# A change to a kernel

A Trainium2 kernel in raw Bass. Each change is traced through the code before it is run; then its result is given, and at the end why.

## The inputs

The reference program's inputs, by name, type and shape:

~~~text
x: float32 [10000, 512]
src: int32 [2500]
dst: int32 [2500]
L0_gnn_W_self: float32 [3, 512, 512]
L0_gnn_W_neigh: float32 [3, 512, 512]
L0_gnn_b: float32 [3, 512]
L0_mix_Wq: float32 [512, 512]
L0_mix_bq: float32 [512]
L0_mix_Wk: float32 [512, 512]
L0_mix_bk: float32 [512]
L0_mix_Wv: float32 [512, 512]
L0_mix_bv: float32 [512]
L0_mix_Wp: float32 [512, 512]
L0_mix_bp: float32 [512]
L0_mix_gamma_q: float32 [1]
L0_mix_beta_q: float32 [1]
L0_mix_gamma_k: float32 [1]
L0_mix_beta_k: float32 [1]
L0_mix_qG1: float32 [64, 64]
L0_mix_qG2: float32 [64, 64]
L0_mix_kG1: float32 [64, 64]
L0_mix_kG2: float32 [64, 64]
L0_ffn_Wg: float32 [512, 8]
L0_ffn_W1: float32 [8, 512, 32]
L0_ffn_b1: float32 [8, 32]
L0_ffn_W2: float32 [8, 32, 512]
L0_ffn_b2: float32 [8, 512]
~~~

## The kernel

This version passes the check below. Parts that the changes do not touch are left out, as marked.

~~~python
from contextlib import ExitStack
import numpy as np
import concourse.bass as bass
from concourse import mybir
F32 = mybir.dt.float32
F32R = mybir.dt.float32r
I32 = mybir.dt.int32
U32 = mybir.dt.uint32
ACT = mybir.ActivationFunctionType
ALU = mybir.AluOpType
AX = mybir.AxisListType
P = 128
PT = 125
J = 4
GT = PT * J
PA = 112
D = 512
# ... lines 18 to 27 left out
def need(eng, sem, value):
    if isinstance(value, int) and value <= 0:
        return
    eng.wait_ge(sem, value)
def alone(eng, waited):
    eng.sem_inc(waited, 1)
def tile_steps(eng, body, first, end, groups, peeled=2):
# ... lines 35 to 47 left out
def rows_of(dram, g, j0, j1):
    v = dram.rearrange("(q j) d -> q j d", j=J)
    for a, b in ((0, PA), (PA, PT)):
        yield slice(a, b), v[bass.ds(g * PT + a, b - a), j0:j1, :]
# ... lines 52 to 60 left out
class Pass:
    def __init__(self, nc, name):
        self.nc, self.name, self.ctx, self.sems = nc, name, ExitStack(), []
    def __enter__(self):
        self.ctx.__enter__()
        self.ctx.enter_context(self.nc.allow_non_contiguous_dma(reason="a few thousand words of indices and biases"))
        self.pool_waited, self.dve_waited, self.sp_waited = (self.sem(n) for n in ("pool_waited", "dve_waited", "sp_waited"))
# ... lines 68 to 72 left out
    def sb(self, name, shape, dt=F32):
        return self.ctx.enter_context(self.nc.sbuf_tensor(f"{self.name}_{name}", shape, dt))
    def ps(self, name, shape=(P, 512), dt=F32):
        return self.ctx.enter_context(self.nc.psum_tensor(f"{self.name}_{name}", list(shape), dt))
    def sem(self, name):
        self.sems.append(self.nc.alloc_semaphore(f"{self.name}_{name}"))
        return self.sems[-1]
    def block(self):
        return self.ctx.enter_context(self.nc.Block())
class Weights:
# ... lines 83 to 94 left out
    def split_hi(self, act, i):
        act.wait_ge(self.loaded[i % 2], 16 * (i // 2 + 1))
        act.activation(self.hi[i][:, :, :], self.raw[i % 2][:, :, :], ACT.Identity, scale=self.scales[i]).then_inc(self.hi_done, 1)
    def split_lo(self, dve, i):
        dve.wait_ge(self.hi_done, i + 1)
        dve.scalar_tensor_tensor(self.lo[i][:, :, :], self.raw[i % 2][:, :, :], self.scales[i],
                                 self.hi[i][:, :, :].bitcast(F32), ALU.mult, ALU.subtract).then_inc(self.lo_done, 1)
    def split_chunk_hi(self, act, c):
        act.wait_ge(self.loaded[0], 16)
        act.activation(self.hi[0][:, c, :], self.raw[0][:, c, :], ACT.Copy).then_inc(self.hi_done, 1)
    def split_chunk_lo(self, dve, c):
        dve.wait_ge(self.hi_done, c + 1)
        dve.tensor_tensor(self.lo[0][:, c, :], self.raw[0][:, c, :], self.hi[0][:, c, :].bitcast(F32), ALU.subtract).then_inc(self.lo_done, 1)
# ... lines 108 to 126 left out
def build_pass_a(nc, k, arg, N, E, acc):
    G = N // GT
    assert E // PT == G
    with Pass(nc, "a") as w:
# ... lines 131 to 150 left out
        rank, below, rank_i = w.sb("rank", [PT, 1]), w.sb("below", [PT, 1]), w.sb("rank_i", [PT, 1], I32)
        absent, no_dst = w.sb("absent", [PT, N // PT], I32), w.sb("no_dst", [1, 2])
# ... lines 153 to 197 left out
        def _(sp):
# ... lines 199 to 211 left out
            sp.dma_start(k.drow[0:PT, 0:E].bitcast(I32), arg["dst"].rearrange("(o e) -> o e", o=1).partition_broadcast(PT)).then_inc(edges_in, 16)
            sp.dma_start(k.edge_dst[:, :].bitcast(I32), arg["dst"].rearrange("(t p) -> p t", p=PT)).then_inc(edges_in, 16)
            sp.dma_start(k.edge_src[:, :].bitcast(I32), arg["src"].rearrange("(t p) -> p t", p=PT)).then_inc(edges_in, 16)
            sp.wait_ge(filled, 2)
            sp.dma_start(k.slot_map[0:N, :].rearrange("(p q) o -> p (q o)", p=PT), absent[:, :]).then_inc(fills_out, 16)
# ... lines 217 to 221 left out
            def body(g):
                sp.wait_ge(xn_done, J * (g + 1))
                alone(sp, w.sp_waited)
                if not is_last(g):
                    load_group(sp, x, arg["x"], g + 1, x_in)
                for i in range(2):
                    store_pair(sp, k.hs[0], xn, g, 2 * i, xn_out)
                for i in range(2):
                    sp.wait_ge(p1_done, J * g + 2 * i + 2)
                    alone(sp, w.sp_waited)
                    store_pair(sp, k.ps[0], pout, g, 2 * i, p_out[i])
                for i in range(2):
                    sp.wait_ge(phi_done, 2 * J * g + J + 2 * i + 2)
                    alone(sp, w.sp_waited)
                    store_pair(sp, k.phi_q, phq, g, 2 * i, q_out[i])
# ... lines 237 to 244 left out
        def _(pool):
# ... lines 246 to 250 left out
            def rstds(g):
                pool.wait_ge(aggr, J * (g + 1))
                alone(pool, w.pool_waited)
# ... lines 254 to 256 left out
            def body(g):
                for j in range(J):
                    pool.wait_ge(xn_done, J * g + j + 1)
                    need(pool, acc_done, J * (g - 1) + j + 1)
                    alone(pool, w.pool_waited)
                    pool.tensor_copy(xs[0][:, j, :], xn[:, j, :]).then_inc(xs_hi, 1)
                    pool.wait_ge(xs_hi, J * g + j + 1)
                    pool.tensor_tensor(xs[1][:, j, :], xn[:, j, :], xs[0][:, j, :].bitcast(F32), ALU.subtract).then_inc(xs_lo, 1)
                if not is_last(g):
                    rstds(g + 1)
                for j in range(J):
                    pool.wait_ge(phi_done, 2 * J * g + j + 1)
                    need(pool, acc_done, J * (g - 1) + j + 1)
                    alone(pool, w.pool_waited)
                    pool.tensor_copy(ph[0][:, j, :], phk[:, j % 2, :]).then_inc(ph_hi, 1)
                    pool.wait_ge(ph_hi, J * g + j + 1)
                    pool.tensor_tensor(ph[1][:, j, :], phk[:, j % 2, :], ph[0][:, j, :].bitcast(F32), ALU.subtract).then_inc(ph_lo, 1)
                    need(pool, kacc_done, J * g + j)
                    pool.tensor_tensor(k.kacc[:, :], k.kacc[:, :], phk[:, j % 2, :], ALU.add).then_inc(kacc_done, 1)
                pool.wait_ge(edge_ready, 4 * (g + 1))
                alone(pool, w.pool_waited)
                at = bass.IndirectOffsetOnAxis(ap=rank_i[:, :], axis=0)
                pool.indirect_dma_start(out=k.edges_sorted[:, :], out_offset=at, in_=k.edge[:, :], in_offset=None).then_inc(scattered, 16)
                pool.indirect_dma_start(out=k.dst_sorted[:, :], out_offset=at, in_=k.edge[:, 1:2], in_offset=None).then_inc(scattered, 16)
# ... lines 281 to 348 left out
        def _(act):
            def turn(g):
                for j in range(J):
                    act.wait_ge(t_full, J * g + j + 1)
                    act.activation(xt[0][:, :, j * PT:(j + 1) * PT], ring[j][:, 0:GT].rearrange("p (c t) -> p c t", c=C),
                                   ACT.Copy).then_inc(t_hi, 1)
# ... lines 355 to 358 left out
            def sketch(g, q):
# ... lines 360 to 370 left out
                for j in range(J):
                    for b in range(2):
# ... lines 373 to 375 left out
                        act.activation(gz[:, b, :].rearrange("p (a r) -> p a r", a=2),
                                       ring[n][0:PT, :].rearrange("p (a m r) -> p a m r", a=2, m=2)[:, :, 0, :],
                                       ACT.Copy).then_inc(gz_done, 1)
# ... lines 379 to 381 left out
            def body(g):
                if isinstance(g, int) and g == 0:
                    wt.split_hi(act, WS)
                project(g, 0, k_full, k_hi)
                if isinstance(g, int) and g == 0:
                    act.wait_ge(g_in, 128)
                    act.activation(g_hi[:, :, :], g_raw[:, :, :], ACT.Copy).then_inc(g_hi_done, 1)
                    wt.split_hi(act, WQ)
                for j in range(J):
                    act.wait_ge(p1_full, J * g + j + 1)
                    if j % 2 == 0:
                        need(act, p_out[j // 2], 32 * g)
                    act.activation(pout[:, j, :], ring[j][0:PT, :], ACT.Copy).then_inc(p1_done, 1)
                sketch(g, 0)
                project(g, 1, q_full, q_hi)
                if not is_last(g):
                    turn(g + 1)
                sketch(g, 1)
            act.wait_ge(small_in, 96)
            wt.split_hi(act, WK)
# ... lines 402 to 405 left out
        def _(dve):
            def norm(g):
                dve.wait_ge(x_in, 32 * (g + 1))
                for j in range(J):
                    dve.bn_stats(stat[:, j, :], x[:, j, :]).then_inc(stats, 1)
                    if j:
                        dve.wait_ge(stats, J * g + j)
                        alone(dve, w.dve_waited)
                        dve.bn_aggr(mv[:, j - 1, :], stat[:, j - 1, :]).then_inc(aggr, 1)
                dve.wait_ge(stats, J * (g + 1))
                alone(dve, w.dve_waited)
                dve.bn_aggr(mv[:, J - 1, :], stat[:, J - 1, :]).then_inc(aggr, 1)
                dve.wait_ge(rstd_done, g + 1)
                need(dve, xn_out, 64 * g)
                need(dve, xs_lo, J * g)
                need(dve, t_hi, J * g)
                for j in range(J):
                    dve.tensor_scalar(xn[:, j, :], x[:, j, :], mv[:, j, 0:1], rstd[:, j:j + 1], ALU.subtract, ALU.mult).then_inc(xn_done, 1)
            def turn(g):
                for j in range(J):
                    dve.wait_ge(t_hi, J * g + j + 1)
                    dve.tensor_tensor(xt[1][:, :, j * PT:(j + 1) * PT], ring[j][:, 0:GT].rearrange("p (c t) -> p c t", c=C),
                                      xt[0][:, :, j * PT:(j + 1) * PT].bitcast(F32), ALU.subtract).then_inc(t_done, 1)
            def project(g, i, hi_done, done):
                for m in range(C):
                    dve.wait_ge(hi_done, C * g + m + 1)
                    dve.scalar_tensor_tensor(zt[1][:, m, :], ring[m][:, 0:GT], zb[:, i, m:m + 1], zt[0][:, m, :].bitcast(F32),
                                             ALU.add, ALU.subtract).then_inc(done, 1)
            def sketch(g, q):
                for j in range(J):
                    at = sketch_at(g, q, j)
                    for b in range(2):
                        n = (2 * j + b) % 4
                        dve.wait_ge(gz_done, 2 * at + b + 1)
                        if b == 0:
                            need(dve, phi_done, at - 1)
                        dve.tensor_tensor(half[:, j % 2, b * 2 * P:(b + 1) * 2 * P].rearrange("p (a r) -> p a r", a=2),
                                          ring[n][0:PT, :].rearrange("p (a m r) -> p a m r", a=2, m=2)[:, :, 1, :],
                                          gz[:, b, :].rearrange("p (a r) -> p a r", a=2), ALU.mult).then_inc(half_done, 1)
            def rank_edges(g):
                d, low, half_row = k.edge_dst[:, bass.ds(g, 1)], k.edge_low[:, bass.ds(g, 1)], E // 2
                done = 6 * g
                for i in range(4):
                    need(dve, counted, done + i)
                    dve.tensor_scalar(hit[:, :], k.drow[0:PT, (i % 2) * half_row:(i % 2 + 1) * half_row], (d, low)[i // 2], 0.0,
                                      ALU.is_lt, ALU.add, accum_out=count[:, i:i + 1]).then_inc(counted, 1)
                own = k.drow[0:PT, bass.ds(g * PT, PT)]
                dve.wait_ge(counted, done + 4)
                dve.scalar_tensor_tensor(hit[:, 0:PT], own, d, k.earlier[:, :], ALU.is_equal, ALU.mult,
                                         accum_out=count[:, 4:5]).then_inc(counted, 1)
                dve.wait_ge(counted, done + 5)
                dve.tensor_scalar(own, own, -0.5, None, ALU.add).then_inc(counted, 1)
                need(dve, scattered, 32 * g)
                dve.scalar_tensor_tensor(rank[:, :], count[:, 0:1], count[:, 1:2], count[:, 4:5], ALU.add, ALU.add).then_inc(edge_step, 1)
                dve.scalar_tensor_tensor(below[:, :], count[:, 2:3], -1.0, count[:, 3:4], ALU.add, ALU.add).then_inc(edge_step, 1)
                dve.tensor_copy(k.edge[:, 0:1], k.edge_src[:, bass.ds(g, 1)]).then_inc(edge_ready, 1)
                dve.tensor_copy(k.edge[:, 1:2], d).then_inc(edge_ready, 1)
                dve.wait_ge(edge_step, 2 * g + 2)
                dve.tensor_tensor(k.edge[:, 2:3], rank[:, :], below[:, :], ALU.subtract).then_inc(edge_ready, 1)
                dve.tensor_copy(rank_i[:, :], rank[:, :]).then_inc(edge_ready, 1)
            def body(g):
                if isinstance(g, int) and g == 0:
                    wt.split_lo(dve, WS)
                project(g, 0, k_hi, k_done)
                if isinstance(g, int) and g == 0:
                    dve.wait_ge(g_hi_done, 1)
                    dve.tensor_tensor(g_lo[:, :, :], g_raw[:, :, :], g_hi[:, :, :].bitcast(F32), ALU.subtract).then_inc(g_lo_done, 1)
                    wt.split_lo(dve, WQ)
                if not is_last(g):
                    norm(g + 1)
                sketch(g, 0)
                project(g, 1, q_hi, q_done)
                if isinstance(g, int) and g == 0:
                    dve.wait_ge(edges_in, 48)
                    dve.tensor_copy(k.drow[0:PT, 0:E], k.drow[0:PT, 0:E].bitcast(I32)).then_inc(cast, 1)
                    dve.tensor_copy(k.edge_dst[:, :], k.edge_dst[:, :].bitcast(I32)).then_inc(cast, 1)
                    dve.tensor_copy(k.edge_src[:, :], k.edge_src[:, :].bitcast(I32)).then_inc(cast, 1)
                    dve.wait_ge(cast, 3)
                    dve.tensor_scalar(k.edge_low[:, :], k.edge_dst[:, :], -0.75, None, ALU.add).then_inc(cast, 1)
                    dve.wait_ge(cast, 4)
                rank_edges(g)
                if not is_last(g):
                    turn(g + 1)
                sketch(g, 1)
            norm(0)
            dve.wait_ge(small_in, 96)
            for i in range(2):
                dve.tensor_scalar(zb[:, i, :], zb_raw[:, i, :], gam[:, 2 * i:2 * i + 1], gam[:, 2 * i + 1:2 * i + 2],
                                  ALU.mult, ALU.add).then_inc(zb_done, 2)
            turn(0)
            wt.split_lo(dve, WK)
            groups(dve, body)
# ... lines 498 to 506 stand in the diff
        agg = w.sb("agg", [P, 2, C, PE1])
        aggs = [w.sb(f"aggs{i}", [P, 2, C, PE1], F32R) for i in "hl"]
# ... lines 509 to 519 stand in the diff
            return not isinstance(n, int) or 0 <= n < T
        def steps(eng, body):
            tile_steps(eng, body, -J, T, T // J, 1)
        @block.sync
        def _(sp):
            def body(s, j):
                if ahead and isinstance(s, int) and s == 1:
                    ahead.load(sp)
                if l == 0 and isinstance(s, int) and s == T - 1:
                    sp.wait_ge(slot_out, 16 * T)
                    sp.dma_start(k.slots[:, :, :], k.slot_map[0:N, :].rearrange("(g p j) o -> p g (j o)", p=PT, j=J)).then_inc(slots_in, 16)
                if ok(s):
                    sp.wait_ge(z_done, s + 1)
                    alone(sp, w.sp_waited)
                    for a, b in ((0, PA), (PA, PT)):
                        sp.dma_start(k.z[bass.ds(s * PT + a, b - a), :], z[a:b, j % 2, :]).then_inc(z_out[j % 2], 16)
            steps(sp, body)
            for r in range(2):
                sp.wait_ge(z_out[r], 16 * T)
            if l == 0:
# ... lines 540 to 570 stand in the diff
                n, jn = s + 2, (j + 2) % J
# ... lines 572 to 578 stand in the diff
                if ok(n):
                    act.wait_ge(agg_done, C * (n + 1))
                    need(act, z_full, n - 1)
                    act.activation(aggs[0][:, r, :, :], agg[:, r, :, :], ACT.Copy).then_inc(agg_hi, 1)
            steps(act, body)
        @block.tensor
        def _(pe):
            def body(s, j):
                n, r = s + 1, slot2(j + 1)
                if ok(n):
                    pe.wait_ge(same_done, n + 1)
                    pe.wait_ge(split_lo, n + 1)
                    need(pe, agg_done, C * (n - 1))
                    for c in range(C):
                        for i in range(2):
                            mm = pe.matmul(pagg[r][:, c * PE1:(c + 1) * PE1], split[i][:, r, c * P:(c + 1) * P], same[:, r, :],
                                           start=(i == 0), stop=(i == 1))
                    mm.then_inc(sum_full, 1)
                r = j % 2
                if ok(s):
                    pe.wait_ge(agg_lo, s + 1)
                    need(pe, z_done, s - 1)
                    for c in range(C):
                        mm = three(pe, pz[r][0:PT, :], aggs[0][:, r, c, 0:PT], aggs[1][:, r, c, 0:PT], k.w_neigh[0][:, c, :], k.w_neigh[1][:, c, :],
                                   c == 0, c == C - 1)
                    mm.then_inc(z_full, 1)
            steps(pe, body)
        @block.vector
        def _(dve):
            def body(s, j):
                n, r = s + 1, slot2(j + 1)
                if ok(n):
                    dve.wait_ge(sum_full, n + 1)
                    dve.wait_ge(first_done, n + 1)
                    need(dve, agg_done, C * n)
                    need(dve, agg_lo, n - 1)
                    for c in range(C):
                        dve.scalar_tensor_tensor(agg[:, r, c, :], first_run[:, r, :], agg[:, 1 - r, c, PT:PE1], pagg[r][:, c * PE1:(c + 1) * PE1],
                                                 ALU.mult, ALU.add).then_inc(agg_done, 1)
                if ahead and isinstance(s, int) and s >= T - C:
                    ahead.split_chunk_lo(dve, s - (T - C))
                m, q = s + 2, j % 2
                if ok(m):
                    need(dve, agg_done, C * (m - 1))
                    need(dve, sum_full, m - 1)
                    dve.tensor_scalar(same[:, q, :], k.drow[0:PT, bass.ds(m * PT, PE1)], k.dst[:, bass.ds(m, 1)], None, ALU.is_equal).then_inc(same_done, 1)
                    dve.tensor_scalar(first_run[:, q, :], k.drow[:, bass.ds(m * PT, PE1)], k.drow[:, bass.ds(m * PT, 1)], None, ALU.is_equal).then_inc(first_done, 1)
                if ok(n):
                    dve.wait_ge(agg_hi, n + 1)
                    dve.tensor_tensor(aggs[1][:, r, :, :], agg[:, r, :, :], aggs[0][:, r, :, :].bitcast(F32), ALU.subtract).then_inc(agg_lo, 1)
                if ok(s):
                    dve.wait_ge(z_full, s + 1)
                    need(dve, z_out[q], 32 * ((s - q) // 2))
                    dve.scalar_tensor_tensor(z[:, q, :], pz[q][0:PT, :], k.rdeg[:, bass.ds(s, 1)], k.bias[0:PT, l, :], ALU.mult, ALU.add).then_inc(z_done, 1)
            dve.memset(agg[:, 1, :, :], 0.0).then_inc(carry_zero, 1)
            dve.wait_ge(carry_zero, 1)
            steps(dve, body)
def build_layer(nc, k, arg, l, N, E):
    G = N // GT
    NT = G * J
    SUM, NORM = 3, 2
    with Pass(nc, f"l{l}") as w:
        ahead = Weights(w, [arg["L0_gnn_W_neigh"][l]], kept=k.w_neigh)
        pin, rows = w.sb("pin", [PT, J, D]), w.sb("rows", [PT, J, D])
        zin, index = w.sb("zin", [PT, J, D]), w.sb("index", [PT, J], I32)
        junk = w.sb("junk", [PT, D])
        ss, floor, rnorm = w.sb("ss", [PT, J]), w.sb("floor", [PT, J]), w.sb("rnorm", [PT, J])
        h = w.sb("h", [PT, J, D])
        ht = [w.sb(f"ht{i}", [P, 2, C, PT], F32R) for i in "hl"]
        pout = w.sb("pout", [PT, J, D])
        pt = [w.ps(f"pt{i}") for i in range(2)]
        pp = [w.ps(f"pp{i}") for i in range(2)]
        p_in = [w.sem(f"p_in{i}") for i in range(2)]
        z_in = [w.sem(f"z_in{i}") for i in range(J)]
        h_out = [w.sem(f"h_out{i}") for i in range(2)]
        p_out = [w.sem(f"p_out{i}") for i in range(2)]
        prefilled, index_done, sum_done, ss_done, floor_done, rnorm_done, h_done = (w.sem(n) for n in (
            "prefilled", "index_done", "sum_done", "ss_done", "floor_done", "rnorm_done", "h_done"))
        t_full, t_hi, t_lo, p_full, p_done = (w.sem(n) for n in ("t_full", "t_hi", "t_lo", "p_full", "p_done"))
        block = w.block()
        def group(n, j):
            return (n - j) // J
        def ok(n):
            return not isinstance(n, int) or 0 <= n < NT
        def steps(eng, body):
            tile_steps(eng, body, -SUM - 4, NT, G)
        @block.sync
        def _(sp):
            def body(s, j):
                if isinstance(s, int) and s == 0:
                    ahead.load(sp)
                n, jn = s + SUM, (j + SUM) % J
                if ok(n) and jn % 2 == 1 and ok(n + J):
                    sp.wait_ge(sum_done, n + 1)
                    alone(sp, w.sp_waited)
                    load_pair(sp, pin, k.ps[l - 1], group(n, jn) + 1, jn - 1, p_in[jn // 2])
                n, jn = s + NORM, (j + NORM) % J
                if ok(n) and jn % 2 == 1:
                    sp.wait_ge(h_done, n + 1)
                    alone(sp, w.sp_waited)
                    store_pair(sp, k.hs[l], h, group(n, jn), jn - 1, h_out[jn // 2])
                if ok(s) and j % 2 == 1:
                    sp.wait_ge(p_done, s + 1)
                    alone(sp, w.sp_waited)
                    store_pair(sp, k.ps[l], pout, group(s, j), j - 1, p_out[j // 2])
            for i in range(2):
                load_pair(sp, pin, k.ps[l - 1], 0, 2 * i, p_in[i])
            steps(sp, body)
# ... lines 687 to 690 left out
        def _(pool):
            def gather(n, j):
                need(pool, sum_done, n - J + 1)
                alone(pool, w.pool_waited)
                pool.tensor_copy(index[:, j:j + 1], k.slots[:, :, :].rearrange("p g j -> p (g j)")[:, bass.ds(n, 1)]).then_inc(index_done, 1)
                pool.wait_ge(prefilled, n + 1)
                pool.wait_ge(index_done, n + 1)
                alone(pool, w.pool_waited)
                pool.indirect_dma_start(out=zin[:, j, :], out_offset=None, in_=k.z[:, :],
                                        in_offset=bass.IndirectOffsetOnAxis(ap=index[:, j:j + 1], axis=0),
                                        bounds_check=E - 1, oob_is_err=False).then_inc(z_in[j], 16)
            def body(s, j):
                n, jn = s + NORM, (j + NORM) % J
                if ok(n):
                    pool.wait_ge(ss_done, n + 1)
                    alone(pool, w.pool_waited)
                    pool.tensor_scalar(floor[:, jn:jn + 1], ss[:, jn:jn + 1], NORM_EPS2, None, ALU.max).then_inc(floor_done, 1)
                    pool.wait_ge(floor_done, n + 1)
                    pool.tensor_tensor(rnorm[:, jn:jn + 1], floor[:, jn:jn + 1], k.minus_half[0:PT, 0:1], ALU.pow).then_inc(rnorm_done, 1)
                if ok(s + 6) and not (isinstance(s, int) and s + 6 < J):
                    gather(s + 6, (j + 6) % J)
            for j in range(J):
                gather(j, j)
            steps(pool, body)
        @block.vector
        def _(dve):
            def body(s, j):
                n, jn = s + SUM, (j + SUM) % J
                if ok(n):
                    dve.wait_ge(p_in[jn // 2], 32 * (group(n, jn) + 1))
                    dve.wait_ge(z_in[jn], 16 * (group(n, jn) + 1))
                    need(dve, h_done, n - J + 1)
                    dve.tensor_tensor(rows[:, jn, :], pin[:, jn, :], zin[:, jn, :], ALU.add).then_inc(sum_done, 1)
                    dve.wait_ge(sum_done, n + 1)
                    dve.scalar_tensor_tensor(junk[:, :], rows[:, jn, :], 0.0, rows[:, jn, :], ALU.max, ALU.mult,
                                             accum_out=ss[:, jn:jn + 1]).then_inc(ss_done, 1)
                if isinstance(s, int) and 0 <= s - (NT - 2 * J) < C:
                    ahead.split_chunk_lo(dve, s - (NT - 2 * J))
                m = s + 1
                if ok(m):
                    r = (j + 1) % 2
                    dve.wait_ge(t_hi, m + 1)
                    dve.tensor_tensor(ht[1][:, r, :, :].rearrange("p c t -> p (c t)"), pt[r][:, 0:GT],
                                      ht[0][:, r, :, :].rearrange("p c t -> p (c t)").bitcast(F32), ALU.subtract).then_inc(t_lo, 1)
            steps(dve, body)
        @block.scalar
        def _(act):
            def prefill(n, j):
                need(act, sum_done, n - J + 1)
                act.activation(zin[:, j, :], k.bias[0:PT, l - 1, :], ACT.Copy).then_inc(prefilled, 1)
            def body(s, j):
                if ok(s + 7) and not (isinstance(s, int) and s + 7 < J):
                    prefill(s + 7, (j + 7) % J)
                n, jn = s + NORM, (j + NORM) % J
                if ok(n):
                    act.wait_ge(rnorm_done, n + 1)
                    need(act, t_full, n - J + 1)
                    need(act, h_out[jn // 2], 32 * group(n, jn))
                    act.activation(h[:, jn, :], rows[:, jn, :], ACT.Relu, scale=rnorm[:, jn:jn + 1]).then_inc(h_done, 1)
                if isinstance(s, int) and 0 <= s - (NT - 2 * J) < C:
                    ahead.split_chunk_hi(act, s - (NT - 2 * J))
                m = s + 1
                if ok(m):
                    r = (j + 1) % 2
                    act.wait_ge(t_full, m + 1)
                    need(act, p_full, m - 1)
                    act.activation(ht[0][:, r, :, :].rearrange("p c t -> p (c t)"), pt[r][:, 0:GT], ACT.Copy).then_inc(t_hi, 1)
                if ok(s):
                    act.wait_ge(p_full, s + 1)
                    need(act, p_out[j // 2], 32 * group(s, j))
                    act.activation(pout[:, j, :], pp[j % 2][0:PT, :], ACT.Copy).then_inc(p_done, 1)
            for j in range(J):
                prefill(j, j)
            steps(act, body)
        @block.tensor
        def _(pe):
            def body(s, j):
                m = s + 1
                if ok(m):
                    r, jm = (j + 1) % 2, (j + 1) % J
                    pe.wait_ge(h_done, m + 1)
                    need(pe, t_lo, m - 1)
                    for c in range(C):
                        mm = pe.transpose(pt[r][:, c * PT:(c + 1) * PT], h[:, jm, c * P:(c + 1) * P], k.ident[0:PT, 0:PT])
                    mm.then_inc(t_full, 1)
                if ok(s):
                    r = j % 2
                    pe.wait_ge(t_lo, s + 1)
                    need(pe, p_done, s - 1)
                    for c in range(C):
                        mm = three(pe, pp[r][0:PT, :], ht[0][:, r, c, :], ht[1][:, r, c, :], k.w_self[0][:, c, :], k.w_self[1][:, c, :], c == 0, c == C - 1)
                    mm.then_inc(p_full, 1)
            steps(pe, body)
def build_attention_matrix(nc, k, arg, acc, m_hi, m_lo, N, E):
    T = E // PT
    with Pass(nc, "m") as w:
# ... lines 787 to 798 left out
        cols = w.sb("cols", [PT, T, 4])
        after = w.sb("after", [PT, T])
        own, is_last, inner, shift, target, row = (w.sb(n, [PT, T]) for n in ("own", "is_last", "inner", "shift", "target", "row"))
        own_i = w.sb("own_i", [PT, T], I32)
# ... lines 803 to 815 left out
        def _(pool):
            pool.memset(kv[:, :, :], 0.0).then_inc(zeroed, 1)
            pool.iota(own_i[:, :], pattern=[[PT, T]], base=0, channel_multiplier=1).then_inc(own_done, 1)
        @block.scalar
        def _(act):
            for c in range(C):
                act.activation(a[:, c, :], acc[c][:, :], ACT.Copy).then_inc(a_done, 1)
            ahead.split_hi(act, 0)
            for c in range(C):
                act.wait_ge(m_full, c + 1)
                act.activation(mf[:, c, :], bank[c][:, :], ACT.Copy).then_inc(m_done, 1)
                act.wait_ge(m_done, c + 1)
                act.activation(m_hi[:, c, :], mf[:, c, :], ACT.Copy).then_inc(hi_done, 1)
# ... lines 829 to 847 left out
        def _(dve):
# ... lines 849 to 858 left out
            dve.tensor_copy(k.src[:, :], cols[:, :, 0]).then_inc(edge_step, 1)
# ... lines 860 to 862 left out
            dve.tensor_copy(k.slot_rows[:, :, 1], own_i[:, :]).then_inc(edge_step, 1)
# ... lines 864 to 868 left out
            dve.scalar_tensor_tensor(shift[:, :], k.dst[:, :], float(-N), own[:, :], ALU.add, ALU.subtract).then_inc(edge_step, 1)
# ... lines 870 to 880 left out
            ahead.split_lo(dve, 0)
            for c in range(C):
                dve.wait_ge(hi_done, c + 1)
                dve.tensor_tensor(m_lo[:, c, :], mf[:, c, :], m_hi[:, c, :].bitcast(F32), ALU.subtract).then_inc(lo_done, 1)
            dve.wait_ge(edge_step, 9)
            dve.tensor_copy(k.slot_rows[:, :, 0], row[:, :]).then_inc(edge_step, 1)
def build_pass_d(nc, k, arg, out, m_hi, m_lo, N, E):
# ... lines 888 to 892 left out
    with Pass(nc, "d") as w:
# ... lines 894 to 900 left out
        expert_i = w.sb("expert_i", [PT, NE], I32)
        pin, qin, xin = (w.sb(n, [PT, J, D]) for n in ("pin", "qin", "xin"))
        zin, index = w.sb("zin", [PT, J, D]), w.sb("index", [PT, J], I32)
# ... lines 904 to 929 left out
        prefilled, index_done, sum_done, relu_done, ss_done, floor_done, rnorm_done, h_done, xh_done = (w.sem(n) for n in (
            "prefilled", "index_done", "sum_done", "relu_done", "ss_done", "floor_done", "rnorm_done", "h_done", "xh_done"))
# ... lines 932 to 941 left out
        def ok(n):
            return not isinstance(n, int) or 0 <= n < NT
        def steps(eng, body):
            tile_steps(eng, body, -6, NT + 4, G)
        @block.sync
        def _(sp):
# ... lines 948 to 960 left out
            def body(s, j):
                n, jn = s + 1, (j + 1) % J
                if ok(n) and jn % 2 == 1 and ok(n + J):
                    sp.wait_ge(xh_done, n + 1)
                    alone(sp, w.sp_waited)
                    load_pair(sp, xin, arg["x"], group(n, jn) + 1, jn - 1, x_in[jn // 2])
                n, jn = s + 2, (j + 2) % J
                if ok(n) and jn % 2 == 1 and ok(n + J):
                    sp.wait_ge(qn_done, n + 1)
                    alone(sp, w.sp_waited)
                    load_pair(sp, qin, k.phi_q, group(n, jn) + 1, jn - 1, q_in[jn // 2])
                    sp.wait_ge(h_done, n + 1)
                    alone(sp, w.sp_waited)
                    load_pair(sp, pin, k.ps[2], group(n, jn) + 1, jn - 1, p_in[jn // 2])
                n = s - 4
                if ok(n) and j % 2 == 1:
                    sp.wait_ge(res_done, n + 1)
                    alone(sp, w.sp_waited)
                    store_pair(sp, out, res, group(n, j), j - 1, o_out[j // 2])
            steps(sp, body)
# ... lines 981 to 983 left out
        def _(pool):
# ... lines 985 to 994 left out
            def gather(n, j):
                need(pool, sum_done, n - J + 1)
                alone(pool, w.pool_waited)
                pool.tensor_copy(index[:, j:j + 1], k.slots[:, :, :].rearrange("p g j -> p (g j)")[:, bass.ds(n, 1)]).then_inc(index_done, 1)
                pool.wait_ge(prefilled, n + 1)
                pool.wait_ge(index_done, n + 1)
                alone(pool, w.pool_waited)
                pool.indirect_dma_start(out=zin[:, j, :], out_offset=None, in_=k.z[:, :],
                                        in_offset=bass.IndirectOffsetOnAxis(ap=index[:, j:j + 1], axis=0),
                                        bounds_check=E - 1, oob_is_err=False).then_inc(z_in[j], 16)
            def body(s, j):
                n, r = s - 1, slot2(j - 1)
                if ok(n):
                    pool.wait_ge(aggr, n + 1)
                    alone(pool, w.pool_waited)
# ... lines 1010 to 1014 left out
                if ok(n):
                    pool.wait_ge(ss_done, n + 1)
                    alone(pool, w.pool_waited)
# ... lines 1018 to 1036 left out
                if ok(s + 5) and not (isinstance(s, int) and s + 5 < J):
                    gather(s + 5, (j + 5) % J)
            for j in range(J):
                gather(j, j)
            steps(pool, body)
        @block.tensor
        def _(pe):
# ... lines 1044 to 1097 left out
            steps(pe, body)
        @block.scalar
        def _(act):
            def prefill(n, j):
                need(act, sum_done, n - J + 1)
                act.activation(zin[:, j, :], k.bias[0:PT, 2, :], ACT.Copy).then_inc(prefilled, 1)
            for j in range(J):
                prefill(j, j)
            act.activation(bp[:, :], k.bp[0:2 * S, :], ACT.Copy).then_inc(w_hi, 1)
            act.wait_ge(one_set, 2)
            act.activation(one[:, :], one_raw[:, :], ACT.Copy).then_inc(w_hi, 1)
            def hidden_weights():
                act.wait_ge(w_in, 16 * (NE + 2))
                act.activation(b1[:, :], b1_raw[:, :], ACT.Copy).then_inc(w_hi, 1)
                act.activation(w1[0][:, :, :], w1_raw[:, :, :], ACT.Copy).then_inc(w_hi, 1)
            def output_weights():
                act.wait_ge(w2_in, 64)
                act.activation(w2[:, :, :], w2_raw[:, :, :], ACT.Copy).then_inc(w_hi, 1)
            def body(s, j):
# ... lines 1117 to 1124 left out
                if ok(n):
                    act.wait_ge(tq_full, n + 1)
                    need(act, mix_full, n - 1)
                    act.activation(qt[0][:, slot2(j + 1), :], b_tq[:, 0:C * PT], ACT.Copy).then_inc(tq_hi, 1)
# ... lines 1129 to 1149 left out
                if ok(n):
                    act.wait_ge(ty_full, n + 1)
                    need(act, hid_full, n - 1)
                    act.activation(yt[0][:, slot2(j - 1), :], b_ty[:, 0:C * PT], ACT.Copy).then_inc(ty_hi, 1)
                n = s - 3
                if ok(n):
                    act.wait_ge(ts_full, n + 1)
                    need(act, out_full, n)
                    act.activation(st[:, :], b_ts[:, 0:(HC + 1) * PT], ACT.Copy).then_inc(ts_hi, 1)
# ... lines 1159 to 1162 left out
            steps(act, body)
        @block.vector
        def _(dve):
            dve.wait_ge(w_hi, 2)
            dve.tensor_tensor(bp[S:2 * S, :], k.bp[S:2 * S, :], bp[S:2 * S, :].bitcast(F32), ALU.subtract).then_inc(w_lo, 1)
# ... lines 1168 to 1170 left out
            def hidden_weights():
                dve.wait_ge(w_hi, 4)
                dve.tensor_tensor(b1[S:2 * S, :], b1_raw[S:2 * S, :], b1[S:2 * S, :].bitcast(F32), ALU.subtract).then_inc(w_lo, 1)
                dve.tensor_tensor(w1[1][:, :, :], w1_raw[:, :, :], w1[0][:, :, :].bitcast(F32), ALU.subtract).then_inc(w_lo, 1)
            def output_weights():
                dve.wait_ge(w_hi, 5)
                dve.tensor_tensor(w2_lo[:, :, :], w2_raw[:, 0:HC, :], w2[:, 0:HC, :].bitcast(F32), ALU.subtract).then_inc(w_lo, 1)
                dve.tensor_tensor(w2[S:2 * S, HC, :], w2_raw[S:2 * S, HC, :], w2[S:2 * S, HC, :].bitcast(F32), ALU.subtract).then_inc(w_lo, 1)
            SCORE = 9
            def body(s, j):
                n, r = s - 3, slot2(j - 3)
                gate, done = ok(n), SCORE * n
                if gate:
                    dve.wait_ge(hid_full, n + 1)
                    alone(dve, w.dve_waited)
# ... lines 1186 to 1188 left out
                    dve.tensor_scalar(gap[:, :], b_w1[0:PT, FE:FG], top[:, 0:1], None, ALU.subtract).then_inc(gap_done, 1)
                    alone(dve, w.dve_waited)
                    dve.max_index(top_i[:, :], top[:, :], b_w1[0:PT, FE:FG]).then_inc(index_found, 1)
                m = s - 2
                if ok(m):
                    dve.wait_ge(ty_hi, m + 1)
                    dve.tensor_tensor(yt[1][:, slot2(j), :], b_ty[:, 0:C * PT], yt[0][:, slot2(j), :].bitcast(F32), ALU.subtract).then_inc(ty_lo, 1)
# ... lines 1196 to 1228 left out
                if ok(m):
                    dve.wait_ge(tq_hi, m + 1)
                    dve.tensor_tensor(qt[1][:, slot2(j + 1), :], b_tq[:, 0:C * PT], qt[0][:, slot2(j + 1), :].bitcast(F32), ALU.subtract).then_inc(tq_lo, 1)
# ... lines 1232 to 1267 left out
                if ok(n):
                    dve.wait_ge(ts_hi, n + 1)
                    dve.tensor_tensor(st_lo[:, :], b_ts[:, 0:HC * PT], st[:, 0:HC * PT].bitcast(F32), ALU.subtract).then_inc(ts_lo, 1)
                    third = (slice(2 * S, 3 * S), slice(HC * PT, (HC + 1) * PT))
                    dve.tensor_tensor(st[third], b_ts[third], st[third].bitcast(F32), ALU.subtract).then_inc(ts_lo, 1)
                if ok(s):
                    dve.wait_ge(stat_done, s + 1)
                    alone(dve, w.dve_waited)
# ... lines 1276 to 1280 left out
            steps(dve, body)
_INS = ["x", "src", "dst", "L0_gnn_W_self", "L0_gnn_W_neigh", "L0_gnn_b", "L0_mix_Wq", "L0_mix_bq", "L0_mix_Wk",
# ... lines 1283 to 1287 left out
def build(nc, arg, out):
    N = arg["x"].shape[0]
    E = arg["src"].shape[0]
    T = E // PT
    G = N // GT
    assert arg["x"].shape[1] == D and N % GT == 0 and T % J == 0 and T > 2 * J and T == G
# ... lines 1294 to 1297 left out
    k.hs = [dram(f"h{l}", [N, D]) for l in range(3)]
# ... lines 1299 to 1301 left out
    k.slot_map = dram("slot_map", [N + E, 1], I32)
    with ExitStack() as ctx:
        def sb(name, shape, dt=F32):
            return ctx.enter_context(nc.sbuf_tensor(name, shape, dt))
# ... lines 1306 to 1308 left out
        k.src, k.dst, k.rdeg = sb("src", [PT, T], I32), sb("dst", [PT, T]), sb("rdeg", [PT, T])
        k.drow = sb("drow", [P, E + 2])
        k.edge_src, k.edge_dst, k.edge_low = (sb(n, [PT, T]) for n in ("edge_src", "edge_dst", "edge_low"))
        k.edge, k.earlier = sb("edge", [PT, 4]), sb("earlier", [PT, PT])
        k.slot_rows = sb("slot_rows", [PT, T, 2], I32)
        k.slots = sb("slots", [PT, G, J], I32)
# ... lines 1315 to 1340 left out
~~~

## The check

Each version is built for the chip and then run in the instruction-level simulator with its race detector on. The run must end, and the outputs must be finite and agree with the reference within bounds. A version can fail by a data race, a semaphore race, a deadlock, NaN or inf, wrong values, a read of memory that it has not written, or a refusal by the build. The simulator fills memory that was never written with NaN and refuses most reads of bytes that still belong to an earlier tile.

## Change 1, to the kernel above

~~~diff
--- before.py
+++ after.py
@@ -498,9 +498,10 @@
 def build_neighbours(nc, k, arg, l, N, E):
     T = E // PT
     PE1 = PT + 1
+    AHEAD = 2 * J
     with Pass(nc, f"z{l}") as w:
         ahead = Weights(w, [arg["L0_gnn_W_self"][l + 1]], kept=k.w_self) if l < 2 else None
-        got, index = w.sb("got", [PT, J, D]), w.sb("index", [PT, J], I32)
+        got = w.sb("got", [PT, T, D])
         split = [w.sb(f"split{i}", [PT, 2, D], F32R) for i in "hl"]
         same = w.sb("same", [PT, 2, PE1], F32R)
         first_run = w.sb("first_run", [P, 2, PE1])
@@ -509,11 +510,10 @@
         z = w.sb("z", [PT, 2, D])
         pagg = [w.ps(f"pagg{i}") for i in range(2)]
         pz = [w.ps(f"pz{i}") for i in range(2)]
-        index_done, gathered = w.sem("index_done"), [w.sem(f"gathered{i}") for i in range(J)]
+        gathered = [w.sem(f"gathered{i}") for i in range(J)]
         split_hi, split_lo, same_done, first_done, sum_full, carry_zero, agg_done, agg_hi, agg_lo, z_full, z_done = (w.sem(n) for n in (
             "split_hi", "split_lo", "same_done", "first_done", "sum_full", "carry_zero", "agg_done", "agg_hi", "agg_lo", "z_full", "z_done"))
-        slot = w.sb("slot", [PT, 2], I32)
-        slot_done, slot_out, slots_in = w.sem("slot_done"), w.sem("slot_out"), w.sem("slots_in")
+        slot_out, slots_in = w.sem("slot_out"), w.sem("slots_in")
         z_out = [w.sem(f"z_out{i}") for i in range(2)]
         block = w.block()
         def ok(n):
@@ -540,31 +540,26 @@
                 sp.wait_ge(slots_in, 16)
         @block.gpsimd
         def _(pool):
-            def body(s, j):
-                n, jn = s + 2, (j + 2) % J
+            def gather(n):
+                pool.indirect_dma_start(out=got[:, n, :], out_offset=None, in_=k.hs[l][:, :],
+                                        in_offset=bass.IndirectOffsetOnAxis(ap=k.src[:, n:n + 1], axis=0)).then_inc(gathered[n % J], 16)
+            def body(s, j):
+                n = s + 2
                 if ok(n):
                     pool.wait_ge(split_hi, n + 1)
                     need(pool, sum_full, n - 1)
-                    pool.tensor_tensor(split[1][:, j % 2, :], got[:, jn, :], split[0][:, j % 2, :].bitcast(F32), ALU.subtract).then_inc(split_lo, 1)
-                n = s + J
-                if ok(n):
-                    need(pool, split_lo, n - J + 1)
-                    alone(pool, w.pool_waited)
-                    pool.tensor_copy(index[:, j:j + 1], k.src[:, bass.ds(n, 1)]).then_inc(index_done, 1)
-                    pool.wait_ge(index_done, n + 1)
-                    alone(pool, w.pool_waited)
-                    pool.indirect_dma_start(out=got[:, j, :], out_offset=None, in_=k.hs[l][:, :],
-                                            in_offset=bass.IndirectOffsetOnAxis(ap=index[:, j:j + 1], axis=0)).then_inc(gathered[j], 16)
+                    pool.tensor_tensor(split[1][:, j % 2, :], got[:, n, :], split[0][:, j % 2, :].bitcast(F32), ALU.subtract).then_inc(split_lo, 1)
+                n = s + AHEAD + 2
+                if ok(n):
+                    gather(n)
                 n = s + 3
                 if l == 0 and ok(n):
-                    need(pool, slot_out, 16 * n)
-                    alone(pool, w.pool_waited)
-                    pool.tensor_copy(slot[:, :], k.slot_rows[:, bass.ds(n, 1), :].rearrange("p t c -> p (t c)")).then_inc(slot_done, 1)
-                    pool.wait_ge(slot_done, n + 1)
-                    alone(pool, w.pool_waited)
-                    pool.indirect_dma_start(out=k.slot_map[:, :], in_offset=None, in_=slot[:, 1:2],
-                                            out_offset=bass.IndirectOffsetOnAxis(ap=slot[:, 0:1], axis=0)).then_inc(slot_out, 16)
-            steps(pool, body)
+                    pool.indirect_dma_start(out=k.slot_map[:, :], in_offset=None, in_=k.slot_rows[:, n, 1:2],
+                                            out_offset=bass.IndirectOffsetOnAxis(ap=k.slot_rows[:, n, 0:1], axis=0)).then_inc(slot_out, 16)
+            for n in range(AHEAD):
+                gather(n)
+            for s in range(-2, T):
+                body(s, s % J)
         @block.scalar
         def _(act):
             def body(s, j):
@@ -572,7 +567,7 @@
                 if ok(n):
                     act.wait_ge(gathered[jn], 16 * ((n - jn) // J + 1))
                     need(act, sum_full, n - 1)
-                    act.activation(split[0][:, j % 2, :], got[:, jn, :], ACT.Copy).then_inc(split_hi, 1)
+                    act.activation(split[0][:, j % 2, :], got[:, bass.ds(n, 1), :].rearrange("p t d -> p (t d)"), ACT.Copy).then_inc(split_hi, 1)
                 if ahead and isinstance(s, int) and s >= T - C:
                     ahead.split_chunk_hi(act, s - (T - C))
                 n, r = s + 1, slot2(j + 1)
~~~

### Trace

1. The diff, hunk by hunk.
- Hunk 1 adds `AHEAD = 2 * J` = 8. `got` becomes `[PT, T, D]`, and `index` goes.
- Hunk 2 drops `index_done`, `slot` and `slot_done`. It keeps `gathered` as J = 4 semaphores, plus `slot_out` and `slots_in`.
- Hunk 3 rewrites the Pool block. `gather(n)` goes to `got[:, n, :]` with offsets straight from `k.src`. The slot scatter reads `k.slot_rows` directly. A prologue issues 8 gathers, and a static loop `for s in range(-2, T)` replaces `steps(pool, body)`.
- Hunk 4 makes the ScalarE copy read `got` at `bass.ds(n, 1)`.

2. Space. `got` grows from 4 * 2048 = 8192 bytes per partition to T * 2048. The assertion `T > 2 * J` with `T % J == 0` gives T of at least 12, so at least 24576 bytes. The full list of allocations is not printed, so no total can be formed and no refusal can be shown.

3. New operands. `k.src[:, n:n+1]` is an int32 `[PT, 1]` column of a `[PT, T]` tensor. The old `index[:, j:j+1]` was also a column of a wider tensor. `k.src` is written in `build_attention_matrix` by `dve.tensor_copy(k.src[:, :], cols[:, :, 0])`, an earlier pass. `k.slot_rows[:, n, 0:1]` and `[:, n, 1:2]` are int32 `[PT, 1]` columns too, and that pass writes both (`row` into column 0, `own_i` into column 1). The names exist and have writers.

4. Does each tile get gathered? The prologue issues n = 0..7. In the loop `n = s + AHEAD + 2`, so s = -2 gives 8, s = -1 gives 9, and with T = 12, s = 1 gives 11 and s = 2 gives 12, which `ok` refuses. Every n from 0 to T-1 is issued once, into its own slice. The removed `need(pool, split_lo, n - J + 1)` protected reuse of a slot; no slice is reused now, so the write-after-read hazard it covered is gone.

5. The removed wait also implied a bound on the gathers in flight per semaphore. In the old code gather 4 used `gathered[0]` and needed `split_lo >= 1`. That required `split_hi >= 1`, which ScalarE raised only after waiting for `gathered[0] >= 16`. Gather 0 had therefore completed before gather 4 was issued.

6. Does anything still separate them? The new prologue issues gather 0, 1, 2, 3, then 4, 5, 6, 7, with no wait between. Gathers 0 and 4 both carry `.then_inc(gathered[0], 16)`. At s = -2, Pool waits for `split_hi >= 1`, then issues gather 8, also on `gathered[0]`. ScalarE's wait for tile 0 is `gathered[0] >= 16 * ((0 - 0)//4 + 1)` = 16. Gather 0 gives 16 and gather 4 gives another 16, unordered with that wait. The value 16 can be made of, say, 12 completions of gather 0 and 4 of gather 4.

7. Could one Pool queue order the completions? The Trainium skill's page on DMA states that a DMA raises its semaphore from engines that finish independently, and that two DMAs in flight on one semaphore can let a wait pass before the first has landed. It asks for one semaphore per in-flight slot. Placing both on one queue is not an ordering of their completions. The suspicion stands: a wait that different increments can meet. The same pairing holds for 1 and 5, 2 and 6, 3 and 7. A middle trip: tile 4 waits for `gathered[0] >= 32`, while gather 8 may be in flight beside gather 4. Only the last gather on each semaphore has a wait for the full total.

8. Consequence for data: ScalarE would read `got[:, 0, :]` with some rows not yet landed, so the access to `got` also loses its ordering. That is the effect of the semaphore ambiguity, not a separate cause.

9. The slot scatter. Its sources are constant in this pass, so dropping the private `slot` copy leaves no reuse hazard. The only consumer wait is SP's `sp.wait_ge(slot_out, 16 * T)`, meant as a total; several scatters in flight are harmless for such a wait.

10. Is the total reached? The scatter uses `n = s + 3`. The old `steps` began at -J = -4, so s = -3 gave n = 0. The new loop starts at s = -2, giving n = 1 first. With T = 12, s = 8 gives 11 and s = 9 gives 12, refused. Scatters cover n = 1..11, that is T - 1 = 11, and `slot_out` ends at 176 while SP waits for 192. No other printed line of this pass raises `slot_out`. SP at s = T-1 of layer 0 stays blocked: a hang, on every schedule that gets there.

11. Remaining places. The split for n = s + 2 starts at 0 and ends at T-1, with `split_hi >= n + 1` and `sum_full >= n - 1` kept. ScalarE's `got[:, bass.ds(n, 1), :]` rearranged to `p (t d)` is `[125, 512]` and matches the output. Step 10 is thus the only count that goes short.

12. Weighing. Two faults stand. The missing scatter of tile 0 blocks SP at the last step of layer 0's neighbour pass. The shared `gathered` semaphores are ambiguous from that pass's first gather wait, and gathers 0 and 4 are issued without a wait on every schedule. With the race detector on, the semaphore fault is met at the start of the pass and the hang at its end. The forecast is a semaphore race on `gathered[0]`, with the `slot_out` hang as the alternative should the detector accept the shared increments.

Verdict before the run: it fails with a semaphore race (chance of passing: 2 in 100).

### Result

The version failed with a semaphore race.

~~~text
SemaphoreRace: Activation (I-3030) waits for semaphore $106 z0_gathered0 >= 16, which can be met by Pool (I-2854) (incremented it to 16) and also by Pool (I-2866) (incremented it to 32): on hardware the wait may pass after either.
~~~

## Trying a fix

Step 6 found it: Activation waits for z0_gathered0 >= 16, and Pool's gathers 0 and 4 (to 16, to 32) both feed it unordered. Eight gathers need eight semaphores, which a static ScalarE loop can select. Step 10's missing tile 0 scatter is restored with `n = s + 2`.

~~~diff
--- before.py
+++ after.py
@@ -511,5 +511,5 @@
         pagg = [w.ps(f"pagg{i}") for i in range(2)]
         pz = [w.ps(f"pz{i}") for i in range(2)]
-        gathered = [w.sem(f"gathered{i}") for i in range(J)]
+        gathered = [w.sem(f"gathered{i}") for i in range(AHEAD)]
         split_hi, split_lo, same_done, first_done, sum_full, carry_zero, agg_done, agg_hi, agg_lo, z_full, z_done = (w.sem(n) for n in (
             "split_hi", "split_lo", "same_done", "first_done", "sum_full", "carry_zero", "agg_done", "agg_hi", "agg_lo", "z_full", "z_done"))
@@ -543,5 +543,5 @@
             def gather(n):
                 pool.indirect_dma_start(out=got[:, n, :], out_offset=None, in_=k.hs[l][:, :],
-                                        in_offset=bass.IndirectOffsetOnAxis(ap=k.src[:, n:n + 1], axis=0)).then_inc(gathered[n % J], 16)
+                                        in_offset=bass.IndirectOffsetOnAxis(ap=k.src[:, n:n + 1], axis=0)).then_inc(gathered[n % AHEAD], 16)
             def body(s, j):
                 n = s + 2
@@ -553,5 +553,5 @@
                 if ok(n):
                     gather(n)
-                n = s + 3
+                n = s + 2
                 if l == 0 and ok(n):
                     pool.indirect_dma_start(out=k.slot_map[:, :], in_offset=None, in_=k.slot_rows[:, n, 1:2],
@@ -566,5 +566,5 @@
                 n, jn = s + 2, (j + 2) % J
                 if ok(n):
-                    act.wait_ge(gathered[jn], 16 * ((n - jn) // J + 1))
+                    act.wait_ge(gathered[n % AHEAD], 16 * (n // AHEAD + 1))
                     need(act, sum_full, n - 1)
                     act.activation(split[0][:, j % 2, :], got[:, bass.ds(n, 1), :].rearrange("p t d -> p (t d)"), ACT.Copy).then_inc(split_hi, 1)
@@ -576,5 +576,6 @@
                     need(act, z_full, n - 1)
                     act.activation(aggs[0][:, r, :, :], agg[:, r, :, :], ACT.Copy).then_inc(agg_hi, 1)
-            steps(act, body)
+            for s in range(-2, T):
+                body(s, s % J)
         @block.tensor
         def _(pe):
~~~

Gather n follows Pool's wait for `split_hi >= n - 7`, which ScalarE raises only after its wait for gather n - 8, so each semaphore has one gather in flight. Scatters now cover 0 to T - 1 and reach 16 * T. Four more semaphores are needed. The larger risk is the unserialized scatters into `k.slot_map`, whose writes a conservative detector could call a data race. A pass remains more likely than not. Chance of passing: 70 in 100.

The patched version passed the check.

The run confirms that eight semaphores and the new scatter range pass together, and no data race on `k.slot_map` was reported; the patched version was not run on a chip. The patch cures the fault and keeps eight gathers in flight. It gives up ScalarE's `steps` loop for one written out over all T, and issues each slot scatter one step later. The scatter hunk was not tested alone, so the hang of step 10 stays a recount.

## Why change 1 failed

The rule comes from the message and from the Trainium skill's DMA page: the engines of a DMA finish independently, so DMAs in flight together need separate semaphores when a wait is for less than their total. Before the change, gather n was issued behind Pool's wait for `split_hi >= n - 1`, which held it until the earlier one on its semaphore had been waited for; `need(pool, split_lo, n - J + 1)` only implied the same again. The page reports stale data from such sharing on trn2, so a chip run could be harmed too: ScalarE may read rows of `got[:, 0, :]` that have not landed.

The trace in hindsight. Steps 5 and 6 decided it: step 5 showed that gather 0 had completed before gather 4 was issued in the old code, and step 6 showed the prologue issuing both with no wait between. The result settles what step 12 left open: the detector does not accept the shared increments, so the run stops at the shared semaphore and not at the hang. Step 10's second fault stands in the failing version: `range(-2, T)` with `n = s + 3` skips slot scatter 0. Its hang was not run. The patched version does not have it, because its scatter uses `n = s + 2` under the same range. Starting the range at -3 instead would, with `n = s + AHEAD + 2`, have issued gather 7 a second time. Step 2 formed no space total because allocations are left out; the patched version keeps `got` at the same size, so it fits there. Its pass also bears out step 9: several scatters in flight are accepted by the check, with a wait for their total.

To carry over. When a change deepens DMA prefetch or removes a slot-reuse wait, check for each completion semaphore that the removed wait was not also what kept two DMAs on it from being in flight together; separate destination slices do not separate the counts. Sharing stays safe where the later DMA is ordered after the wait for the earlier one or after the increments which that wait counts, or where the only wait is for the total, as with `slot_out`.
